# A change to a kernel

A Trainium2 kernel in Tile for eight cores. Each change is traced through the code before it is run; then its result is given, and at the end why.

## The inputs

From the reference program:

~~~python
kernel_name = 'mk_macaron_d1_jaxref_r8_84358b'
~~~

The reference program's inputs, by name, type and shape, before any split over the cores:

~~~text
L0_attn_x: bfloat16 [8, 512, 128]
L0_attn_wq: bfloat16 [128, 1024]
L0_attn_wk: bfloat16 [128, 1024]
L0_attn_wv: bfloat16 [128, 1024]
L0_attn_wo: bfloat16 [1024, 128]
L0_attn_ws1: bfloat16 [128, 32]
L0_attn_bs1: bfloat16 [32]
L0_attn_ws2: bfloat16 [32, 1]
L0_attn_bs2: bfloat16 [1]
L0_ffn_gate_w: bfloat16 [8, 128]
L0_ffn_wg: bfloat16 [8, 512, 128]
L0_ffn_wu: bfloat16 [8, 512, 128]
L0_ffn_wd: bfloat16 [8, 128, 512]
~~~

## The kernel

This version passes the check below. Parts that the changes do not touch are left out, as marked.

~~~python
from concourse import mybir
import concourse.bass as bass
BF = mybir.dt.bfloat16
F32 = mybir.dt.float32
U32 = mybir.dt.uint32
ACT = mybir.ActivationFunctionType
ALU = mybir.AluOpType
AX = mybir.AxisListType
EPS = 1e-5
SCALE = 0.125
NEG = -1.0e30
def input_shard_spec():
    return {"L0_attn_x": (("core_a", "core_b", "hbm"), None, None)}
class K:
    pass
PE, AC, DV, PL = "PE", "ACT", "DVE", "POOL"
TABLE = 1283
BIAS = {('D1', 0): 1500, ('D1', 1): -17500, ('E1', 0): 20000, ('E1', 1): -500, ('QKV', 0): 5500, ('QKV', 1): -2500, ('OUT', 0): 7500, ('OUT', 1): 12000, ('D2', 0): 13000, ('D2', 1): 12500, ('E2', 0): -1000, ('E2', 1): 29000, ('WIN', 0): 6000, ('WIN', 1): 4000, ('WIN', 2): 12000, ('WIN', 3): 12000, ('W', 0): 9000, ('W', 2): -10500}
DMA_T = 4
POOL_E = (1, 5)
ACT_G = (1, 3)
SLOTS = {"A": 2, "B": 4}
class Op:
    __slots__ = ("eng", "fn", "r", "w", "psum", "kind", "prio", "bias", "preds", "succs", "start", "end", "on", "idx", "rel")
class Sched:
    def __init__(self):
        self.ops, self.lastw, self.readers, self.tiles = [], {}, {}, {}
        self.bias = 0
    def add(self, eng, dur, fn, r=(), w=(), psum=None, kind=None, rel=0):
        op = Op()
        op.eng = dict(eng) if isinstance(eng, (list, tuple)) else {eng: dur}
        op.fn, op.r, op.w, op.psum, op.kind, op.rel = fn, list(r), list(w), psum, kind, rel
        op.preds, op.succs, op.idx, op.bias, op.start = {}, {}, len(self.ops), self.bias, None
        for key in op.r:
            if key in self.lastw:
                op.preds[self.lastw[key]] = 1
            self.readers.setdefault(key, []).append(op)
        for key in op.w:
            if key in self.lastw:
                op.preds[self.lastw[key]] = 1
            op.preds.update((q, 1) for q in self.readers.get(key, ()))
        for key in op.w:
            self.lastw[key] = op
            self.readers[key] = []
        op.preds.pop(op, None)
        for q in op.preds:
            q.succs[op] = 1
        for key in op.r + op.w:
            if isinstance(key, tuple) and key[0] == "ps":
                self.tiles.setdefault(key, []).append(op)
        self.ops.append(op)
        return op
    @staticmethod
    def lat(a, b):
        if a == b:
            return 0 if a == PE else 130
        return 200 if a == PE else 160
    def order(self):
        for op in reversed(self.ops):
            d = min(op.eng.values())
            op.prio = d + max((q.prio + 170 for q in op.succs), default=0)
        for op in self.ops:
            op.prio += op.bias
        free = {PE: 0, AC: 0, DV: 0, PL: 0}
        slots = {t: [0] * n for t, n in SLOTS.items()}
        held = {}
        table = None
        cols = {}
        TICK, COLS = 3413, 3060
        def pe_end(t, d, commit=False):
            while d > 0:
                n = int(t // TICK)
                slow = 1 if cols.get(n - 1, 0) >= COLS else 1.62
                room = (n + 1) * TICK - t
                step = min(room, d * slow)
                if commit:
                    cols[n] = cols.get(n, 0) + step / slow * 1.95
                t, d = t + step, d - step / slow
                if step == room:
                    t = (n + 1) * TICK
            return t
        left = {op.idx: len(op.preds) for op in self.ops}
        ready = [op for op in self.ops if not op.preds]
        done = []
        while ready:
            best = []
            for op in ready:
                if op.psum and not slots[op.psum[1]]:
                    continue
                for e, d in op.eng.items():
                    t = max(free[e], op.rel)
                    for q in op.preds:
                        t = max(t, q.end + self.lat(q.on, e))
                    if op.psum:
                        t = max(t, min(slots[op.psum[1]]) + 150)
                    x = TABLE if e == AC and op.kind and table and op.kind != table else 0
                    best.append((t + x, pe_end(t, d) if e == PE else t + x + d, op, e))
            if not best:
                raise RuntimeError("no PSUM slot left")
            t0 = min(b[0] for b in best)
            c = [b for b in best if b[0] <= t0 + 60]
            top = max(b[2].prio for b in c)
            c = [b for b in best if b[2] in [q[2] for q in c if q[2].prio == top]]
            t, end, op, e = min(c, key=lambda b: (b[1], b[0]))
            op.start, op.end, op.on = t, end, e
            free[e] = end
            if e == PE:
                pe_end(t, op.eng[PE], True)
            if e == AC and op.kind:
                table = op.kind
            if op.psum:
                sl = slots[op.psum[1]]
                sl.remove(min(sl))
                held[op.psum[0]] = op.psum[1]
            for key in dict.fromkeys(op.r + op.w):
                if key in held and all(q.start is not None for q in self.tiles[key]):
                    slots[held.pop(key)].append(max(q.end for q in self.tiles[key]))
            done.append(op)
            ready.remove(op)
# ... lines 120 to 123 left out
        assert len(done) == len(self.ops)
        return sorted(done, key=lambda op: (op.start, op.idx))
def pcopy(n, bf=False, sb=False):
    return ((AC, 52 + 0.833 * n), (DV, 65 + (0.52 if bf else 1.04) * n))
def consts(k):
    nc, p = k.nc, k.cp
    g = nc.gpsimd
    I32 = mybir.dt.int32
    k.mhalf = p.tile([128, 4], F32, name="mhalf")
    k.idf = p.tile([128, 128], F32, name="idf")
    k.idb = p.tile([128, 128], BF, name="idb")
    k.iota8 = p.tile([128, 8], F32, name="iota8")
    k.iota512 = p.tile([128, 512], mybir.dt.float16, name="iota512")
    k.base64 = p.tile([1, 16], BF, name="base64")
    k.ones1 = p.tile([1, 128], BF, name="ones1")
    k.tri = p.tile([128, 128], BF, name="tri")
    k.blk = p.tile([128, 4], BF, name="blk")
    k.onesf = p.tile([128, 1], F32, name="onesf")
    io = p.tile([128, 8], I32, name="io8i")
    ii = p.tile([128, 512], I32, name="io512i")
    i64 = p.tile([1, 16], I32, name="io64i")
    S = k.S
    def ms(t, v, key, d):
        S.add(((PL, d + 20), (DV, d + 5)), 0, lambda on: (nc.vector if on == DV else g).memset(t, v), w=[key], rel=900)
    def sel(t, key, d, **kw):
        S.add(PL, d, lambda on: g.affine_select(out=t, in_=t, compare_op=kw["op"], fill=0.0, pattern=kw["pattern"], base=kw.get("base", 0), channel_multiplier=kw["cm"]), w=[key], rel=1000)
    def iota(t, it, key, d, pat):
        S.add(PL, d, lambda on: g.iota(it, pat, base=0, channel_multiplier=0), w=[key + "i"], rel=1000)
        S.add(((PL, d + 50), (DV, d // 2 + 60)), 0, lambda on: cp(k, on, t, it), r=[key + "i"], w=[key])
    ms(k.idb[:], 1.0, "idb", 115)
    ms(k.idf[:], 1.0, "idf", 115)
# ... lines 155 to 167 left out
def load(k, ins):
    nc, p = k.nc, k.cp
    k.xb = p.tile([128, 4, 128], BF, name="xb")
    nc.sync.dma_start(out=k.xb[:].rearrange("p (a c) h -> p a (c h)", a=2), in_=ins["L0_attn_x"][0].rearrange("(a p c) h -> p a (c h)", a=2, p=128))
    k.gw = p.tile([8, 128], BF, name="gw")
    nc.scalar.dma_start(out=k.gw[:], in_=ins["L0_ffn_gate_w"][:, :])
    k.raw = {}
    for e in range(0, DMA_T, 2):
        for n in ("wg", "wu"):
            k.raw[n, e] = p.tile([128, 2, 4, 128], BF, name=f"{n}r{e}")
            nc.sync.dma_start(out=k.raw[n, e][:].rearrange("p e c h -> p e (c h)"), in_=ins["L0_ffn_" + n][e:e + 2].rearrange("e (p c) h -> p e (c h)", p=128))
        k.raw["wd", e] = p.tile([128, 2, 512], BF, name=f"wdr{e}")
        nc.sync.dma_start(out=k.raw["wd", e][:], in_=ins["L0_ffn_wd"][e:e + 2].rearrange("e d i -> d e i"))
    def tdma(e):
        tg, tu = (p.tile([128, 2, 512], BF, name=f"{n}T{e}") for n in ("wg", "wu"))
        td = [p.tile([128, 4, 128], BF, name=f"wdT{e + i}") for i in range(2)]
        for n, t in (("wg", tg), ("wu", tu)):
            nc.sync.dma_start_transpose(out=t[:].rearrange("h e i -> h (e i)"), in_=ins["L0_ffn_" + n][e:e + 2].rearrange("e i h -> (e i) h"))
        for i in range(2):
            nc.sync.dma_start_transpose(out=td[i][:], in_=ins["L0_ffn_wd"][e + i])
            k.wgT.append(tg[:, i])
            k.wuT.append(tu[:, i])
            k.wdT.append(td[i])
    k.tdma = tdma
    def attn_loads():
        for n in ("wk", "wq", "wv"):
            nc.sync.dma_start(out=getattr(k, n)[:], in_=ins["L0_attn_" + n][:, :])
        nc.sync.dma_start(out=k.wo[:], in_=ins["L0_attn_wo"].rearrange("(c p) d -> p c d", p=128))
    k.attn_loads = attn_loads
    for n in ("wk", "wq", "wv"):
        setattr(k, n, p.tile([128, 1024], BF, name=n))
    k.wo = p.tile([128, 8, 128], BF, name="wo")
    k.wgT, k.wuT, k.wdT = [], [], []
def cp(k, e, out, in_):
    if e == AC:
        k.nc.scalar.copy(out=out, in_=in_)
    elif e == DV:
        k.nc.vector.tensor_copy(out=out, in_=in_)
    else:
        k.nc.gpsimd.tensor_copy(out=out, in_=in_)
def mm(k, out, lhsT, rhs, start=True, stop=True):
    k.nc.tensor.matmul(out, lhsT, rhs, start=start, stop=stop)
def weights(k, e):
    nc, p, S = k.nc, k.cp, k.S
    T = k.T
    for i in range(3):
        ps = ("ps", "wT", e, i)
        name = f"wT{e}_{i}"
        T[name] = p.tile([128, 2, 4, 128], BF, name=name)
        def tr(on, i=i, ps=ps):
            t = T[ps] = k.pp.tile([128, 2, 4, 128], BF, name="wT_ps", tag="B")
            for n in range(2):
                for c in range(4):
                    if i < 2:
                        src = k.raw[("wg", "wu")[n], e][:, i, c, :]
                    else:
                        src = k.raw["wd", e][:, n, :].rearrange("d (p c) -> d c p", c=4)[:, c, :]
                    nc.tensor.transpose(t[:, n, c, :], src, k.idb[:])
        S.add(PE, 440, tr, r=["idb"], w=[ps], psum=(ps, "B"), rel=(4660, 4660, 5450)[i] + 1190 * e)
        S.add(pcopy(1024, True), 0, lambda on, ps=ps, name=name: cp(k, on, T[name][:].rearrange("p n c h -> p (n c h)"), T[ps][:].rearrange("p n c h -> p (n c h)")), r=[ps], w=[name])
    for i in range(2):
# ... lines 229 to 231 left out
def layernorm(k, x, xn, tag, tiles=(0, 1, 2, 3)):
# ... lines 233 to 235 left out
    st = p.tile([128, 4, 6], F32, name="ln_st")
    mv = p.tile([128, 4, 2], F32, name="ln_mv")
    rs = p.tile([128, 4], F32, name="ln_rs")
# ... lines 239 to 245 left out
def gate_prep(k):
    nc = k.nc
    k.gT = k.cp.tile([128, 8], F32, name="gT")
    def f(on):
        k.T["gp"] = k.pp.tile([128, 8], BF, name="gT_ps", tag="B")
        nc.tensor.transpose(k.T["gp"][:], k.gw[:], k.idb[0:8, 0:8])
    k.S.add(PE, 50, f, r=["idb"], w=[("ps", "gp")], psum=(("ps", "gp"), "B"), rel=2200)
    k.S.add(DV, 70, lambda on: nc.vector.tensor_copy(out=k.gT[:], in_=k.T["gp"][:]), r=[("ps", "gp")], w=["gT"])
def norm(k, x, xk, a, tag, outs):
    nc, p, S = k.nc, k.wp, k.S
    st = p.tile([128, 2, 6], F32, name="ln_st" + tag, bufs=2)
    mv = p.tile([128, 2, 2], F32, name="ln_mv" + tag, bufs=2)
    ve = p.tile([128, 2], F32, name="ln_ve" + tag, bufs=2)
    rs = p.tile([128, 2], F32, name="ln_rs" + tag, bufs=2)
    K_ = lambda n, c=0: (n, tag, id(st), c)
    for c in range(2):
        S.add(DV, 202, lambda on, c=c: nc.vector.bn_stats(out=st[:, c, :], in_=x[:, 2 * a + c, :]), r=[(xk, 2 * a + c)], w=[K_("st", c)], rel=2250)
    for c in range(2):
        S.add(DV, 75, lambda on, c=c: nc.vector.bn_aggr(out=mv[:, c, :], in_=st[:, c, :]), r=[K_("st", c)], w=[K_("mv", c)])
# ... lines 265 to 269 left out
def route(k, xn):
    nc, p = k.nc, k.wp
    tp = k.pp.tile([128, 512], F32, name="xnT_ps", tag="ps")
    for t in range(4):
        nc.tensor.transpose(tp[:, t * 128:(t + 1) * 128], xn[:, t, :], k.idf[:])
    xnT = p.tile([128, 512], F32, name="xnT")
    nc.vector.tensor_copy(out=xnT[:], in_=tp[:])
    xnTb = p.tile([128, 512], BF, name="xnTb")
    nc.scalar.copy(out=xnTb[:], in_=tp[:])
    lp = k.pp.tile([128, 4, 8], F32, name="lg_ps", tag="ps")
    for t in range(4):
        nc.tensor.matmul(lp[:, t, :], xnT[:, t * 128:(t + 1) * 128], k.gT[:], start=True, stop=True)
    lg = p.tile([128, 4, 8], F32, name="lg")
    nc.vector.tensor_copy(out=lg[:], in_=lp[:])
    mx = p.tile([128, 4, 8], F32, name="mx")
    ix = p.tile([128, 4, 8], U32, name="ix")
# ... lines 286 to 288 left out
    ixf = p.tile([128, 2, 4], F32, name="ixf")
    nc.vector.tensor_copy(out=ixf[:], in_=ix[:, :, 0:2].rearrange("p t k -> p k t"))
    d = p.tile([128, 4], F32, name="d12")
    nc.vector.tensor_tensor(out=d[:], in0=mx[:, :, 0], in1=mx[:, :, 1], op=ALU.subtract)
    th = p.tile([128, 4], F32, name="th")
    nc.scalar.activation(th[:], d[:], ACT.Tanh, scale=0.5)
    pr = p.tile([128, 2, 4], F32, name="pr")
    nc.vector.tensor_scalar(out=pr[:, 0, :], in0=th[:], scalar1=0.5, scalar2=0.5, op0=ALU.mult, op1=ALU.add)
    nc.vector.tensor_scalar(out=pr[:, 1, :], in0=th[:], scalar1=-0.5, scalar2=0.5, op0=ALU.mult, op1=ALU.add)
    oh = p.tile([128, 2, 4, 8], F32, name="oh")
    for j in range(2):
        nc.vector.tensor_tensor(out=oh[:, j], in0=k.iota8[:].unsqueeze(1).to_broadcast([128, 4, 8]), in1=ixf[:, j, :].unsqueeze(2).to_broadcast([128, 4, 8]), op=ALU.is_equal)
    cw2 = p.tile([128, 2, 4, 8], F32, name="cw2")
    for j in range(2):
        nc.vector.tensor_tensor(out=cw2[:, j], in0=oh[:, j], in1=pr[:, j, :].unsqueeze(2).to_broadcast([128, 4, 8]), op=ALU.mult)
    cw = p.tile([128, 4, 8], F32, name="cw")
    nc.vector.tensor_tensor(out=cw[:], in0=cw2[:, 0], in1=cw2[:, 1], op=ALU.add)
    return cw, xnTb
def ffn_dense(k, x, xo):
    nc, p = k.nc, k.wp
    xn = p.tile([128, 4, 128], F32, name="xn")
    layernorm(k, x, xn, "f")
    cw, xnT = route(k, xn)
    acc = p.tile([128, 4, 128], F32, name="acc")
    nc.vector.memset(acc[:], 0.0)
    for e in range(8):
        hid = p.tile([128, 4, 512], BF, name="hid")
        for c in range(4):
            g = k.pp.tile([128, 512], F32, name="g", tag="ps")
            u = k.pp.tile([128, 512], F32, name="u", tag="ps")
            nc.tensor.matmul(g[:], k.wgT[e][:, c * 128:(c + 1) * 128], xnT[:], start=True, stop=True)
            nc.tensor.matmul(u[:], k.wuT[e][:, c * 128:(c + 1) * 128], xnT[:], start=True, stop=True)
            sg = p.tile([128, 512], BF, name="sg")
            nc.scalar.activation(sg[:], g[:], ACT.Silu)
            nc.vector.tensor_tensor(out=hid[:, c, :], in0=sg[:], in1=u[:], op=ALU.mult)
        y = k.pp.tile([128, 4, 128], F32, name="y", tag="ps")
# ... lines 325 to 330 left out
def attn_full(k, x, xo):
    nc, p = k.nc, k.wp
    k.maskqk = p.tile([128, 128], BF, name="maskqk")
    nc.gpsimd.memset(k.maskqk[:], 0.0)
    nc.gpsimd.affine_select(out=k.maskqk[:], in_=k.maskqk[:], pattern=[[-1, 128]], compare_op=ALU.is_ge, fill=NEG, base=0, channel_multiplier=1)
    xn = p.tile([128, 4, 128], BF, name="xnb")
    layernorm(k, x, xn, "a")
    tp = k.pp.tile([128, 512], BF, name="xaT_ps", tag="tp")
    for t in range(4):
        nc.tensor.transpose(tp[:, t * 128:(t + 1) * 128], xn[:, t, :], k.idb[:])
    xT = p.tile([128, 512], BF, name="xaT")
    nc.vector.tensor_copy(out=xT[:].rearrange("d (a p c) -> d a c p", a=2, c=2), in_=tp[:].rearrange("d (a c p) -> d a c p", a=2, c=2))
    qT = p.tile([128, 8, 512], BF, name="qT")
    kT = p.tile([128, 8, 512], BF, name="kT")
    for c in range(8):
        qp = k.pp.tile([128, 512], F32, name="qp", tag="ps")
        nc.tensor.matmul(qp[:], k.wq[:, c * 128:(c + 1) * 128], xT[:], start=True, stop=True)
        nc.scalar.activation(qT[:, c, :], qp[:], ACT.Copy, scale=SCALE)
        kp = k.pp.tile([128, 512], F32, name="kp", tag="ps")
        nc.tensor.matmul(kp[:], k.wk[:, c * 128:(c + 1) * 128], xT[:], start=True, stop=True)
        nc.vector.tensor_copy(out=kT[:, c, :], in_=kp[:])
    v = p.tile([128, 4, 1024], BF, name="v")
    for t in range(4):
        for hh in range(2):
            vp = k.pp.tile([128, 512], F32, name="vp", tag="ps")
            nc.tensor.matmul(vp[:], xT[:, t * 128:(t + 1) * 128], k.wv[:, hh * 512:(hh + 1) * 512], start=True, stop=True)
            nc.scalar.copy(out=v[:, t, hh * 512:(hh + 1) * 512], in_=vp[:])
    oT = p.tile([128, 8, 512], BF, name="oTr")
    for w in range(4):
        q0 = w * 128
        ob = p.tile([128, 1024], BF, name="ob")
        for h4 in range(4):
            sl = k.pp.tile([128, 4, 128], F32, name="sl", tag="ps")
            sg = k.pp.tile([128, 4, 32], F32, name="sgl", tag="ps")
# ... lines 365 to 372 left out
            s = p.tile([128, 4, 160], F32, name="s")
            nc.vector.tensor_tensor(out=s[:, :, 0:128], in0=sl[:], in1=k.maskqk[:].unsqueeze(1).to_broadcast([128, 4, 128]), op=ALU.add)
            nc.vector.tensor_copy(out=s[:, :, 128:160], in_=sg[:])
            m = p.tile([128, 4, 2], F32, name="m")
# ... lines 377 to 381 left out
            sm = p.tile([128, 4, 2], F32, name="sm")
# ... lines 383 to 385 left out
            pb = p.tile([128, 4, 160], BF, name="pb")
            nc.vector.tensor_tensor(out=pb[:, :, 0:128], in0=s[:, :, 0:128], in1=sm[:, :, 0:1].to_broadcast([128, 4, 128]), op=ALU.mult)
            nc.vector.tensor_tensor(out=pb[:, :, 128:160], in0=s[:, :, 128:160], in1=sm[:, :, 1:2].to_broadcast([128, 4, 32]), op=ALU.mult)
            pl = k.pp.tile([128, 4, 128], BF, name="pl", tag="tp")
            pg = k.pp.tile([32, 4, 128], BF, name="pg", tag="tp")
# ... lines 391 to 394 left out
            plT = p.tile([128, 4, 128], BF, name="plT")
            nc.vector.tensor_copy(out=plT[:], in_=pl[:])
            pgT = p.tile([32, 4, 128], BF, name="pgT")
            nc.scalar.copy(out=pgT[:], in_=pg[:])
            o = k.pp.tile([128, 4, 64], F32, name="o", tag="ps")
            o2 = k.pp.tile([128, 4, 64], F32, name="o2", tag="ps")
# ... lines 401 to 406 left out
            of = p.tile([128, 4, 64], F32, name="of")
            nc.vector.tensor_copy(out=of[:], in_=o[:])
            nc.vector.tensor_tensor(out=ob[:].rearrange("p (c r d) -> p c r d", c=8, r=2)[:, (h4 // 2) * 4:(h4 // 2) * 4 + 4, h4 % 2, :], in0=of[:], in1=o2[:], op=ALU.add)
        ot = k.pp.tile([128, 8, 128], BF, name="ot", tag="tp")
# ... lines 411 to 413 left out
    for t in range(4):
        yp = k.pp.tile([128, 128], F32, name="yp", tag="ps")
# ... lines 416 to 418 left out
def tile_cols(ap, t):
    return ap.rearrange("d (a p c) -> d a c p", a=2, c=2)[:, t // 2, t % 2, :]
def gather_out(k, y, outs):
    nc = k.nc
    every = k.cp.tile([128, 8, 512], BF, name="every")
    with k.tc.collective(replica_groups=[list(range(8))], shared_outs=[every[:]], sems=1) as cc:
        (recv,) = cc.sems
        for sig in cc.barrier_signals:
            k.tc.add_manual_dep(sig, k.late.ins.name, mybir.DependencyInfo(mybir.DependencyClass.NoSync, mybir.DependencyReason.DATA), reason="after the weights' transposes")
        cc.remote_dma_broadcast_einops(every[:], y, remote_sem=recv, repeat="R p f -> S p R f")
        cc.wait_inc(recv, 16, acquire=[every[:]])
    for r in range(8):
        [nc.sync, nc.scalar][r % 2].dma_start(out=outs[0][r].rearrange("(a p c) h -> p a (c h)", a=2, p=128), in_=every[:, r, :].rearrange("p (a f) -> p a f", a=2))
def dispatch(k, f, x, xk, a):
    nc, p, S, T = k.nc, k.wp, k.S, k.T
    t2 = lambda shape, dt, name: p.tile(shape, dt, name=name, bufs=2)
    xn, xnb = t2([128, 2, 128], F32, "xn"), t2([128, 2, 128], BF, "xnfb")
    Q = lambda *n: (f, a) + n
# ... lines 437 to 440 left out
    ps = ("ps", "xnT", f, a)
    def tr(on):
        T[ps] = k.pp.tile([128, 256], F32, name="xnT_ps", tag="B")
        for c in range(2):
            nc.tensor.transpose(T[ps][:, c * 128:(c + 1) * 128], xn[:, c, :], k.idf[:])
    S.add(PE, 260, tr, r=xn2 + ["idf"], w=[ps], psum=(ps, "B"))
    S.add(pcopy(256), 0, lambda on: cp(k, on, xnT[:], T[ps][:]), r=[ps], w=[Q("xnT")])
    pl = ("ps", "lp", f, a)
    def lg(on):
        T[pl] = k.pp.tile([128, 2, 8], F32, name="lg_ps", tag="B")
        for c in range(2):
            mm(k, T[pl][:, c, :], xnT[:, c * 128:(c + 1) * 128], k.gT[:])
    S.add(PE, 140, lg, r=[Q("xnT"), "gT"], w=[pl], psum=(pl, "B"))
    mx, ix = t2([128, 2, 8], F32, "mx"), t2([128, 2, 8], U32, "ix")
    for c in range(2):
        S.add(DV, 77, lambda on, c=c: nc.vector.max(out=mx[:, c, :], in_=T[pl][:, c, :]), r=[pl], w=[Q("mx", c)])
    for c in range(2):
        S.add(DV, 77, lambda on, c=c: nc.vector.max_index(out=ix[:, c, :], in_max=mx[:, c, :], in_values=T[pl][:, c, :]), r=[pl, Q("mx", c)], w=[Q("ix", c)])
    mx2, ix2 = [Q("mx", 0), Q("mx", 1)], [Q("ix", 0), Q("ix", 1)]
    d, th, pr = t2([128, 2], F32, "d12"), t2([128, 2], F32, "th"), t2([128, 2, 2], F32, "pr")
    S.add(PL, 147, lambda on: nc.gpsimd.tensor_tensor(out=d[:], in0=mx[:, :, 0], in1=mx[:, :, 1], op=ALU.subtract), r=mx2, w=[Q("d")])
    S.add(AC, 95, lambda on: nc.scalar.activation(th[:], d[:], ACT.Tanh, scale=0.5), r=[Q("d")], w=[Q("th")])
    S.add(PL, 152, lambda on: nc.gpsimd.tensor_scalar(out=pr[:, :, 0], in0=th[:], scalar1=0.5, scalar2=0.5, op0=ALU.mult, op1=ALU.add), r=[Q("th")], w=[Q("pr", 0)])
    S.add(PL, 152, lambda on: nc.gpsimd.tensor_scalar(out=pr[:, :, 1], in0=th[:], scalar1=-0.5, scalar2=0.5, op0=ALU.mult, op1=ALU.add), r=[Q("th")], w=[Q("pr", 1)])
    oh, ohs = t2([128, 2, 2, 8], F32, "oh"), t2([128, 2, 8], BF, "ohs")
    S.add(DV, 102, lambda on: nc.vector.tensor_tensor(out=oh[:], in0=k.iota8[:].unsqueeze(1).unsqueeze(1).to_broadcast([128, 2, 2, 8]), in1=ix[:, :, 0:2].unsqueeze(3).to_broadcast([128, 2, 2, 8]), op=ALU.is_equal), r=ix2 + ["iota8"], w=[Q("oh")])
    S.add(DV, 85, lambda on: nc.vector.tensor_tensor(out=ohs[:], in0=oh[:, :, 0, :], in1=oh[:, :, 1, :], op=ALU.add), r=[Q("oh")], w=[Q("ohs")])
    pk = ("ps", "rank", f, a)
    def rank(on):
        rp = T[pk] = k.pp.tile([128, 2, 8], F32, name="rank_ps", tag="B")
        rpf = rp[:].rearrange("p c e -> p (c e)")
        mm(k, rpf, k.ones1[:], k.base64[:], True, False)
        mm(k, rpf, k.tri[:], ohs[:].rearrange("p c e -> p (c e)"), False, True)
    S.add(PE, 140, rank, r=[Q("ohs"), "tri", "base64", "ones1"], w=[pk], psum=(pk, "B"))
    rr, sl = t2([128, 2, 2, 8], F32, "rr"), t2([128, 2, 2], F32, "slot")
    S.add(DV, 102, lambda on: nc.vector.tensor_tensor(out=rr[:], in0=oh[:], in1=T[pk][:].unsqueeze(2).to_broadcast([128, 2, 2, 8]), op=ALU.mult), r=[Q("oh"), pk], w=[Q("rr")])
    S.add(DV, 102, lambda on: nc.vector.tensor_reduce(out=sl[:], in_=rr[:], axis=AX.X, op=ALU.add), r=[Q("rr")], w=[Q("sl")])
    P, Pw = t2([128, 2, 512], BF, "P"), t2([128, 2, 512], BF, "Pw")
    W = t2([128, 2, 2, 512], BF, "W")
    xgT = t2([128, 8, 2, 64], BF, "xgT")
    for c in range(2):
        for j in range(2):
            S.add(DV, 323, lambda on, c=c, j=j: nc.vector.tensor_scalar(out=W[:, c, j, :], in0=k.iota512[:], scalar1=sl[:, c, j:j + 1], scalar2=pr[:, c, j:j + 1], op0=ALU.is_equal, op1=ALU.mult), r=[Q("sl"), Q("pr", j), "iota512"], w=[Q("W", c, j)])
        S.add(DV, 335, lambda on, c=c: nc.vector.tensor_tensor(out=Pw[:, c, :], in0=W[:, c, 0, :], in1=W[:, c, 1, :], op=ALU.add), r=[Q("W", c, 0), Q("W", c, 1)], w=[Q("Pw", c)])
        S.add(DV, 202, lambda on, c=c: nc.vector.tensor_scalar(out=P[:, c, :], in0=Pw[:, c, :], scalar1=0.0, scalar2=None, op0=ALU.is_gt), r=[Q("Pw", c)], w=[Q("P", c)])
        pg = ("ps", "xg", f, a, c)
        def gather(on, c=c, pg=pg):
            T[pg] = k.pp.tile([128, 8, 64], F32, name="xg_ps", tag="B")
            mm(k, T[pg][:].rearrange("p e s -> p (e s)"), xnb[:, c, :], P[:, c, :])
        S.add(PE, 300, gather, r=[Q("P", c), Q("xnb")], w=[pg], psum=(pg, "B"))
        S.add(pcopy(512), 0, lambda on, c=c, pg=pg: cp(k, on, xgT[:, :, c, :], T[pg][:]), r=[pg], w=[Q("xgT", c)])
    S.add(DV, 73, lambda on: nc.vector.scalar_tensor_tensor(out=k.rank[:, f, a, :].rearrange("p (c j) -> p c j", c=2), in0=ix[:, :, 0:2], scalar=-64.0, in1=sl[:], op0=ALU.mult, op1=ALU.add), r=ix2 + [Q("sl")], w=[("rank", f, a)])
    PwT = t2([128, 8, 128], BF, "PwT")
    pt = ("ps", "pwT", f, a)
    def wt(on):
        T[pt] = k.pp.tile([128, 8, 128], BF, name="pwT_ps", tag="B")
        for e in range(8):
            for c in range(2):
                nc.tensor.transpose(T[pt][c * 64:(c + 1) * 64, e, :], Pw[:, c, e * 64:(e + 1) * 64], k.idb[:])
    b = S.bias
    S.bias = b - 4000
    S.add(PE, 520, wt, r=[Q("Pw", 0), Q("Pw", 1)], w=[pt], psum=(pt, "B"))
    S.add(pcopy(1024, True), 0, lambda on: cp(k, on, PwT[:], T[pt][:]), r=[pt], w=[Q("PwT")])
    S.bias = b
    return {"xgT": xgT, "PwT": PwT, "ysb": t2([128, 8, 128], BF, "ysb"), "Q": Q}
def experts(k, f, a, H):
    nc, p, S, T, Q = k.nc, k.wp, k.S, k.T, H["Q"]
    for e in range(8):
        xs = H["xgT"][:, e, :, :].rearrange("h c s -> h (c s)")
        pg, py = ("ps", "gu", f, a, e), ("ps", "y", f, a, e // 4)
        def gate(on, n, e=e, pg=pg, xs=xs):
            if n == 0:
                T[pg] = k.pp.tile([128, 2, 512], F32, name="gu", tag="A")
            w = (k.wgT, k.wuT)[n]
            for ci in range(4):
                mm(k, T[pg][:, n, ci * 128:(ci + 1) * 128], w[e][:, ci * 128:(ci + 1) * 128], xs)
        wk, wdk = f"wT{e // 2 * 2}_{e % 2}", f"wT{e // 2 * 2}_2"
        rel = 0 if e < DMA_T else 13500 + 5600 * ((e - DMA_T) // 2)
        xk = [Q("xgT", 0), Q("xgT", 1), wk]
        S.add(PE, 264, lambda on, gate=gate: gate(on, 0), r=xk, w=[pg + ("g",), pg], psum=(pg, "A"), rel=rel)
        S.add(PE, 264, lambda on, gate=gate: gate(on, 1), r=xk + [pg + ("g",)], w=[pg + ("u",), pg])
        sg = p.tile([128, 512], BF, name="sg", bufs=8)
        hid = p.tile([128, 4, 128], BF, name="hidf", bufs=8)
        S.add(AC, 478, lambda on, pg=pg, sg=sg: nc.scalar.activation(sg[:], T[pg][:, 0, :], ACT.Silu), r=[pg + ("g",), pg], w=[Q("sg", e)], kind="silu")
        if e in POOL_E:
            us = p.tile([128, 512], BF, name="us", bufs=4)
            S.add(AC, 478, lambda on, pg=pg, us=us: nc.scalar.copy(out=us[:], in_=T[pg][:, 1, :]), r=[pg + ("u",), pg], w=[Q("us", e)])
            S.add(PL, 1107, lambda on, sg=sg, hid=hid, us=us: nc.gpsimd.tensor_tensor(out=hid[:].rearrange("p a b -> p (a b)"), in0=sg[:], in1=us[:], op=ALU.mult), r=[Q("sg", e), Q("us", e)], w=[Q("hid", e)])
        else:
            S.add(DV, 602, lambda on, pg=pg, sg=sg, hid=hid: nc.vector.tensor_tensor(out=hid[:].rearrange("p a b -> p (a b)"), in0=sg[:], in1=T[pg][:, 1, :], op=ALU.mult), r=[Q("sg", e), pg + ("u",), pg], w=[Q("hid", e)])
        def down(on, e=e, py=py, hid=hid):
            if e % 4 == 0:
                T[py] = k.pp.tile([128, 4, 128], F32, name="yf", tag="B")
            for ci in range(4):
                mm(k, T[py][:, e % 4, :], hid[:, ci, :], k.wdT[e][:, ci, :], ci == 0, ci == 3)
        S.add(PE, 264, down, r=[Q("hid", e), wdk] + ([py + ("a",)] if e % 4 else []), w=[py + (e % 4,)] + ([py, py + ("a",)] if e % 4 == 0 else []), psum=(py, "B") if e % 4 == 0 else None)
        if e % 4 == 3:
            S.add(pcopy(512), 0, lambda on, e=e, py=py: cp(k, on, H["ysb"][:, e - 3:e + 1, :], T[py][:]), r=[py] + [py + (i,) for i in range(4)], w=[Q("ysb", e // 4)])
def combine(k, f, x, xk, xo, xok, a, H):
    nc, S, T, Q = k.nc, k.S, k.T, H["Q"]
    po = ("ps", "of", f, a)
    def comb(on, half):
        if half == 0:
            T[po] = k.pp.tile([128, 2, 512], F32, name="of", tag="A")
        for e in range(4 * half, 4 * half + 4):
            for c in range(2):
                mm(k, T[po][:, c, 0:128], H["PwT"][c * 64:(c + 1) * 64, e, :], H["ysb"][c * 64:(c + 1) * 64, e, :], e == 0, e == 7)
    S.add(PE, 560, lambda on: (comb(on, 0), comb(on, 1)), r=[Q("PwT"), Q("ysb", 0), Q("ysb", 1)], w=[po], psum=(po, "A"))
    for c in range(2):
        t = 2 * a + c
        S.add(DV, 202, lambda on, c=c, t=t: nc.vector.scalar_tensor_tensor(out=xo[:, t, :], in0=T[po][:, c, 0:128], scalar=0.5, in1=x[:, t, :], op0=ALU.mult, op1=ALU.add), r=[po, (xk, t)], w=[(xok, t)])
class Attn:
    def __init__(self, k):
        nc, p, S = k.nc, k.cp, k.S
        self.k = k
        self.xT = p.tile([128, 512], BF, name="xaTf")
        self.qT = p.tile([128, 8, 512], BF, name="qTf")
        self.kT = p.tile([128, 8, 512], BF, name="kTf")
        self.vg = p.tile([128, 4, 4, 65], BF, name="vg")
        self.v = p.tile([128, 4, 16, 65], BF, name="vf")
        self.pg = p.tile([128, 4, 512], BF, name="pgf")
        self.oT = p.tile([128, 8, 512], BF, name="oTf")
        S.add(PL, 900, lambda on: nc.gpsimd.memset(self.vg[:], 0.0), w=["vg0"], r=["blk"])
        S.add(PL, 136, lambda on: nc.gpsimd.tensor_copy(out=self.vg[:, :, :, 64], in_=k.blk[:].unsqueeze(1).to_broadcast([128, 4, 4])), r=["blk"], w=["vg0"])
        S.add(PL, 283, lambda on: nc.gpsimd.memset(self.v[:, :, :, 64:65], 1.0), w=["v1"], r=["blk"])
    def qkv(self, x, xk, a):
        k = self.k
        nc, p, S, T = k.nc, k.wp, k.S, k.T
        h0 = a * 256
        xn = p.tile([128, 2, 128], BF, name="xnb", bufs=2)
        norm(k, x, xk, a, f"a{a}", [(xn, ("xnb", a))])
        pt = ("ps", "xaT", a)
        xT, qT, kT = self.xT[:, h0:h0 + 256], self.qT, self.kT
        def tr(on):
            T[pt] = k.pp.tile([128, 256], BF, name="xaT_ps", tag="B")
            for c in range(2):
                nc.tensor.transpose(T[pt][:, c * 128:(c + 1) * 128], xn[:, c, :], k.idb[:])
        S.add(PE, 140, tr, r=[(("xnb", a), 0), (("xnb", a), 1), "idb"], w=[pt], psum=(pt, "B"))
        S.add(DV, 331, lambda on: nc.vector.tensor_copy(out=xT.rearrange("d (p c) -> d c p", c=2), in_=T[pt][:].rearrange("d (c p) -> d c p", c=2)), r=[pt], w=[("xaT", a)])
        for c in range(0, 8, 2):
            pk = ("ps", "qk", a, c)
            def qk(on, c=c, pk=pk):
                T[pk] = k.pp.tile([128, 2, 2, 256], F32, name="qkp", tag="A")
                for n, w in enumerate((k.wk, k.wq)):
                    for i in range(2):
                        mm(k, T[pk][:, n, i, :], w[:, (c + i) * 128:(c + i + 1) * 128], xT)
            S.add(PE, 540, qk, r=[("xaT", a)], w=[pk], psum=(pk, "A"))
            S.add(pcopy(512), 0, lambda on, c=c, pk=pk: cp(k, on, kT[:, c:c + 2, h0:h0 + 256], T[pk][:, 0]), r=[pk], w=[("kT", a, c)])
            S.add(pcopy(512), 0, lambda on, c=c, pk=pk: cp(k, on, qT[:, c:c + 2, h0:h0 + 256], T[pk][:, 1]), r=[pk], w=[("qT", a, c)])
        if a == 0:
            x32 = p.tile([128, 4, 32], BF, name="x32")
            S.add(PL, 230, lambda on: nc.gpsimd.tensor_copy(out=x32[:], in_=xT[:, 0:32].unsqueeze(1).to_broadcast([128, 4, 32])), r=[("xaT", 0)], w=["x32"])
            for hh in range(2):
                pv = ("ps", "vg", hh)
                def vgm(on, hh=hh, pv=pv):
                    T[pv] = k.pp.tile([128, 512], F32, name="vp", tag="B")
                    mm(k, T[pv][:], x32[:].rearrange("p a b -> p (a b)"), k.wv[:, hh * 512:(hh + 1) * 512])
                S.add(PE, 265, vgm, r=["x32"], w=[pv], psum=(pv, "B"))
                for j in range(4):
                    S.add(((AC, 159), (DV, 198)), 0, lambda on, hh=hh, j=j, pv=pv: cp(k, on, self.vg[32 * j:32 * j + 32, 2 * hh:2 * hh + 2, j, 0:64], T[pv][32 * j:32 * j + 32, :].rearrange("p (g j d) -> p g j d", g=2, j=4)[:, :, j, :]), r=[pv, "vg0"], w=[("vg", hh, j)])
        for c in range(2):
            t = 2 * a + c
            pv = ("ps", "v", t)
            def vm(on, c=c, pv=pv):
                T[pv] = k.pp.tile([128, 16, 64], F32, name="vp2", tag="A")
                for hh in range(2):
                    mm(k, T[pv][:, hh * 8:hh * 8 + 8, :].rearrange("p h d -> p (h d)"), xT[:, c * 128:(c + 1) * 128], k.wv[:, hh * 512:(hh + 1) * 512])
            S.add(PE, 530, vm, r=[("xaT", a)], w=[pv], psum=(pv, "A"))
            for hh in range(2):
                S.add(pcopy(512), 0, lambda on, t=t, pv=pv, hh=hh: cp(k, on, self.v[:, t, 8 * hh:8 * hh + 8, 0:64], T[pv][:, 8 * hh:8 * hh + 8]), r=[pv, "v1"], w=[("v", t, hh)])
        psg = ("ps", "sg", a)
        def gsc(on):
            T[psg] = k.pp.tile([128, 4, 256], F32, name="sgp", tag="A")
            for g in range(4):
                for j in range(4):
                    h = 4 * g + j
                    c, r = h // 2, (h % 2) * 64
                    mm(k, T[psg][32 * j:32 * j + 32, g, :], kT[r:r + 64, c, 0:32], qT[r:r + 64, c, h0:h0 + 256])
        S.add(PE, 500, gsc, r=[("kT", 0, c) for c in range(0, 8, 2)] + [("qT", a, c) for c in range(0, 8, 2)], w=[psg], psum=(psg, "A"))
        S.add(AC, 904, lambda on: nc.scalar.activation(self.pg[:, :, h0:h0 + 256], T[psg][:], ACT.Exp, scale=SCALE), r=[psg], w=[("pg", a)], kind="exp")
    def window(self, w):
        k = self.k
        nc, p, S, T = k.nc, k.wp, k.S, k.T
        kT, qT, v, a = self.kT, self.qT, self.v, w // 2
        q0 = w * 128
        pl = p.tile([128, 2, 2, 4, 128], BF, name="plf", bufs=2)
        for hh in range(2):
            ps = ("ps", "s", w, hh)
            def sc(on, hh=hh, ps=ps):
                T[ps] = k.pp.tile([128, 2, 4, 128], F32, name="sp", tag="A")
                for i in range(4):
                    for r in range(2):
                        c = hh * 4 + i
                        mm(k, T[ps][:, r, i, :], kT[r * 64:r * 64 + 64, c, q0:q0 + 128], qT[r * 64:r * 64 + 64, c, q0:q0 + 128])
            S.add(PE, 280, sc, r=[(n, a, c) for n in ("kT", "qT") for c in (4 * hh, 4 * hh + 2)], w=[ps], psum=(ps, "A"))
            S.add(AC, 904, lambda on, hh=hh, ps=ps: nc.scalar.activation(pl[:, hh], T[ps][:], ACT.Exp, scale=SCALE), r=[ps], w=[("pl0", w, hh)], kind="exp")
            S.add(PL, 1033, lambda on, hh=hh: nc.gpsimd.affine_select(out=pl[:, hh], in_=pl[:, hh], pattern=[[0, 8], [1, 128]], compare_op=ALU.is_ge, fill=0.0, base=0, channel_multiplier=-1), r=[("pl0", w, hh)], w=[("pl", w, hh)])
        ob = p.tile([128, 4, 2, 4, 64], BF, name="obf", bufs=2)
        for g in range(4):
            po = ("ps", "ol", w, g)
            def pv(on, g=g, po=po):
                T[po] = k.pp.tile([128, 2, 512], F32, name="ol", tag="A")
                mm(k, T[po][:, 1, 0:260], self.pg[:, g, q0:q0 + 128], self.vg[:, g, :, :].rearrange("p a b -> p (a b)"))
                for j in range(4):
                    h = 4 * g + j
                    mm(k, T[po][:, 0, 65 * j:65 * j + 65], pl[:, h // 8, h % 2, (h % 8) // 2, :], v[:, w, h, :])
            S.add(PE, 350, pv, r=[("pl", w, g // 2), ("v", w, g // 2), ("pg", a), "v1"] + [("vg", g // 2, j) for j in range(4)], w=[po], psum=(po, "A"))
            rec = k.rec[:, w, g, :, :]
            ov = lambda po=po: T[po][:, :, 0:260].rearrange("p n (j d) -> p n j d", j=4)
            S.add(DV, 115, lambda on, rec=rec, ov=ov: nc.vector.reciprocal(out=rec, in_=ov()[:, :, :, 64]), r=[po], w=[("rec", w, g)])
            if g in ACT_G:
                S.add(DV, 330, lambda on, g=g, rec=rec, ov=ov: nc.vector.tensor_tensor(out=ob[:, g, 0], in0=ov()[:, 0, :, 0:64], in1=rec[:, 0].unsqueeze(2).to_broadcast([128, 4, 64]), op=ALU.mult), r=[po, ("rec", w, g)], w=[("ob", w, g, 0)])
                def gn(on, g=g, rec=rec, ov=ov):
                    for j in range(4):
                        nc.scalar.activation(ob[:, g, 1, j, :], ov()[:, 1, j, 0:64], ACT.Copy, scale=rec[:, 1, j:j + 1])
                S.add(AC, 420, gn, r=[po, ("rec", w, g)], w=[("ob", w, g, 1)])
            else:
                S.add(DV, 602, lambda on, g=g, rec=rec, ov=ov: nc.vector.tensor_tensor(out=ob[:, g], in0=ov()[:, :, :, 0:64], in1=rec.unsqueeze(3).to_broadcast([128, 2, 4, 64]), op=ALU.mult), r=[po, ("rec", w, g)], w=[("ob", w, g, 0), ("ob", w, g, 1)])
        for hh in range(2):
            pt = ("ps", "ot", w, hh)
            def tr(on, hh=hh, pt=pt):
                T[pt] = k.pp.tile([128, 4, 128], F32, name="otp", tag="B")
                for i in range(4):
                    c = 4 * hh + i
                    for n in range(2):
                        mm(k, T[pt][:, i, :], ob[:, c // 2, n, 2 * (c % 2):2 * (c % 2) + 2, :].rearrange("p a b -> p (a b)"), k.idb[:], n == 0, n == 1)
            S.add(PE, 530, tr, r=[("ob", w, 2 * hh + i, n) for i in range(2) for n in range(2)], w=[pt], psum=(pt, "B"))
            S.add(pcopy(512), 0, lambda on, hh=hh, pt=pt: cp(k, on, self.oT[:, 4 * hh:4 * hh + 4, q0:q0 + 128], T[pt][:]), r=[pt], w=[("oT", w, hh)])
    def out(self, x, xk, xo, xok, a):
        k = self.k
        T, S = k.T, k.S
        for t in (2 * a, 2 * a + 1):
            py = ("ps", "yp", t)
            def pr(on, t=t, py=py):
                T[py] = k.pp.tile([128, 128], F32, name="yp", tag="B")
                for c in range(8):
                    mm(k, T[py][:], tile_cols(self.oT[:, c, :], t), k.wo[:, c, :], c == 0, c == 7)
            S.add(PE, 530, pr, r=[("oT", w, hh) for w in (2 * a, 2 * a + 1) for hh in range(2)], w=[py], psum=(py, "B"))
            S.add(DV, 202, lambda on, t=t, py=py: k.nc.vector.tensor_tensor(out=xo[:, t, :], in0=T[py][:], in1=x[:, t, :], op=ALU.add), r=[py, (xk, t)], w=[(xok, t)])
def unsafe_flag(k):
    nc, p = k.nc, k.cp
    rec = k.rec[:].rearrange("p a b c d -> p (a b c d)")
    cl = p.tile([128, 128], F32, name="cl")
    nc.vector.tensor_scalar(out=cl[:], in0=rec, scalar1=1.0e-30, scalar2=1.0e30, op0=ALU.max, op1=ALU.min)
    ok = p.tile([128, 128], F32, name="ok")
    nc.vector.tensor_tensor(out=ok[:], in0=cl[:], in1=rec, op=ALU.is_equal)
    st = p.tile([128, 2], F32, name="flst")
    nc.vector.tensor_reduce(out=st[:, 0:1], in_=ok[:], axis=AX.X, op=ALU.min)
    nc.vector.tensor_reduce(out=st[:, 1:2], in_=k.rank[:].rearrange("p a b c -> p (a b c)"), axis=AX.X, op=ALU.max)
    nc.vector.tensor_scalar(out=st[:, 1:2], in0=st[:, 1:2], scalar1=63.5, scalar2=None, op0=ALU.is_gt)
    bad = p.tile([128, 1], F32, name="bad")
    nc.vector.tensor_scalar(out=st[:, 0:1], in0=st[:, 0:1], scalar1=0.5, scalar2=None, op0=ALU.is_lt)
    nc.vector.tensor_tensor(out=bad[:], in0=st[:, 0:1], in1=st[:, 1:2], op=ALU.add)
    bp = k.pp.tile([1, 1], F32, name="badp", tag="B")
    nc.tensor.matmul(bp[:], bad[:], k.onesf[:], start=True, stop=True)
    fl = p.tile([1, 1], mybir.dt.int32, name="fl")
    nc.vector.tensor_scalar(out=fl[:], in0=bp[:], scalar1=0.5, scalar2=None, op0=ALU.is_gt)
    return fl
def kernel(tc, ins, outs):
# ... lines 700 to 702 left out
    with tc.sbuf_pool(name="cp", bufs=1) as k.cp:
        y = k.cp.tile([128, 4, 128], BF, name="yout")
        x1 = k.cp.tile([128, 4, 128], F32, name="x1")
        x2 = k.cp.tile([128, 4, 128], F32, name="x2")
        k.rank = k.cp.tile([128, 2, 2, 4], F32, name="rank")
        k.rec = k.cp.tile([128, 4, 4, 2, 4], F32, name="rec")
        load(k, ins)
        with tc.sbuf_pool(name="wp", bufs=2) as k.wp, tc.psum_pool(name="pp", bufs=1) as pp:
            class PP:
                def tile(self, shape, dt, name, tag):
                    return pp.tile(shape, dt, name=name, tag=tag, bufs=2 if tag == "A" else 4)
            k.pp = PP()
            S = k.S = Sched()
            k.T = {}
            consts(k)
            st = lambda n, a: setattr(S, "bias", BIAS.get((n, a), 0))
            gate_prep(k)
            H = {}
            for a in range(2):
                st("D1", a)
                H[0, a] = dispatch(k, 0, k.xb, "x0", a)
            for e in range(0, DMA_T, 2):
# ... lines 725 to 730 left out
            for a in range(2):
                st("E1", a)
                experts(k, 0, a, H[0, a])
                combine(k, 0, k.xb, "x0", x1, "x1", a, H[0, a])
                st("QKV", a)
                at.qkv(x1, "x1", a)
                st("WIN", 2 * a)
                at.window(2 * a)
                st("WIN", 2 * a + 1)
                at.window(2 * a + 1)
                st("OUT", a)
                at.out(x1, "x1", x2, "x2", a)
                st("D2", a)
                H[1, a] = dispatch(k, 1, x2, "x2", a)
                st("E2", a)
                experts(k, 1, a, H[1, a])
                combine(k, 1, x2, "x2", y, "y", a, H[1, a])
            ops = S.order()
            E = mybir.EngineType
            with tc.manual_schedule(engines={E.PE, E.Activation, E.DVE, E.Pool}):
                for op in ops:
                    r = op.fn(op.on)
# ... lines 753 to 756 left out
        with tc.If(v != 0, preferred_fallthrough_block=False):
            with tc.sbuf_pool(name="rwp", bufs=1) as k.wp, tc.psum_pool(name="rpp", bufs=1) as pp2:
                class PR:
                    def tile(self, shape, dt, name, tag):
                        return pp2.tile(shape, dt, name=name, tag=tag, bufs=6 if tag == "ps" else 2)
                k.pp = PR()
                x0 = k.wp.tile([128, 4, 128], F32, name="x0")
# ... lines 764 to 769 left out
~~~

## The check

Each version is built for the chip and then run in the instruction-level simulator with its race detector on. The run must end, and the outputs must be finite and agree with the reference within bounds. A version can fail by a data race, a semaphore race, a deadlock, NaN or inf, wrong values, a read of memory that it has not written, or a refusal by the build. The simulator fills memory that was never written with NaN and refuses most reads of bytes that still belong to an earlier tile. Tile gives a tile its slot at its first write; tiles of one tag take their slots in the order in which the code first writes them, while other ready work may be reordered; a deadlock over slots is found when the kernel is built.

## Change 1, to the kernel above

~~~diff
--- before.py
+++ after.py
@@ -15,10 +15,11 @@
     pass
 PE, AC, DV, PL = "PE", "ACT", "DVE", "POOL"
 TABLE = 1283
-BIAS = {('D1', 0): 1500, ('D1', 1): -17500, ('E1', 0): 20000, ('E1', 1): -500, ('QKV', 0): 5500, ('QKV', 1): -2500, ('OUT', 0): 7500, ('OUT', 1): 12000, ('D2', 0): 13000, ('D2', 1): 12500, ('E2', 0): -1000, ('E2', 1): 29000, ('WIN', 0): 6000, ('WIN', 1): 4000, ('WIN', 2): 12000, ('WIN', 3): 12000, ('W', 0): 9000, ('W', 2): -10500}
+BIAS = {('D1', 0): 16000, ('D1', 1): -9000, ('E1', 0): 53500, ('E1', 1): 500, ('QKV', 0): 6500, ('QKV', 1): -26000, ('OUT', 0): -11000, ('OUT', 1): -1000, ('D2', 0): 13500, ('D2', 1): 500, ('E2', 0): 1500, ('E2', 1): 73000, ('WIN', 0): 5000, ('WIN', 1): 4000, ('WIN', 2): 4500, ('WIN', 3): 0, ('W', 0): 7000, ('W', 2): -56000}
 DMA_T = 4
+PEN = 0
 POOL_E = (1, 5)
-ACT_G = (1, 3)
+ACT_G = ()
 SLOTS = {"A": 2, "B": 4}
 class Op:
     __slots__ = ("eng", "fn", "r", "w", "psum", "kind", "prio", "bias", "preds", "succs", "start", "end", "on", "idx", "rel")
@@ -101,7 +102,7 @@
             c = [b for b in best if b[0] <= t0 + 60]
             top = max(b[2].prio for b in c)
             c = [b for b in best if b[2] in [q[2] for q in c if q[2].prio == top]]
-            t, end, op, e = min(c, key=lambda b: (b[1], b[0]))
+            t, end, op, e = min(c, key=lambda b: (b[1] + (PEN if b[3] == DV else 0), b[0]))
             op.start, op.end, op.on = t, end, e
             free[e] = end
             if e == PE:
@@ -578,15 +579,14 @@
         S.add(PE, 140, tr, r=[(("xnb", a), 0), (("xnb", a), 1), "idb"], w=[pt], psum=(pt, "B"))
         S.add(DV, 331, lambda on: nc.vector.tensor_copy(out=xT.rearrange("d (p c) -> d c p", c=2), in_=T[pt][:].rearrange("d (c p) -> d c p", c=2)), r=[pt], w=[("xaT", a)])
         for c in range(0, 8, 2):
-            pk = ("ps", "qk", a, c)
-            def qk(on, c=c, pk=pk):
-                T[pk] = k.pp.tile([128, 2, 2, 256], F32, name="qkp", tag="A")
-                for n, w in enumerate((k.wk, k.wq)):
+            for n, w, dst in (("kT", k.wk, kT), ("qT", k.wq, qT)):
+                pk = ("ps", n, a, c)
+                def qk(on, c=c, pk=pk, w=w):
+                    T[pk] = k.pp.tile([128, 2, 256], F32, name="qkp", tag="B")
                     for i in range(2):
-                        mm(k, T[pk][:, n, i, :], w[:, (c + i) * 128:(c + i + 1) * 128], xT)
-            S.add(PE, 540, qk, r=[("xaT", a)], w=[pk], psum=(pk, "A"))
-            S.add(pcopy(512), 0, lambda on, c=c, pk=pk: cp(k, on, kT[:, c:c + 2, h0:h0 + 256], T[pk][:, 0]), r=[pk], w=[("kT", a, c)])
-            S.add(pcopy(512), 0, lambda on, c=c, pk=pk: cp(k, on, qT[:, c:c + 2, h0:h0 + 256], T[pk][:, 1]), r=[pk], w=[("qT", a, c)])
+                        mm(k, T[pk][:, i, :], w[:, (c + i) * 128:(c + i + 1) * 128], xT)
+                S.add(PE, 264, qk, r=[("xaT", a)], w=[pk], psum=(pk, "B"))
+                S.add(pcopy(512), 0, lambda on, c=c, pk=pk, dst=dst: cp(k, on, dst[:, c:c + 2, h0:h0 + 256], T[pk][:]), r=[pk], w=[(n, a, c)])
         if a == 0:
             x32 = p.tile([128, 4, 32], BF, name="x32")
             S.add(PL, 230, lambda on: nc.gpsimd.tensor_copy(out=x32[:], in_=xT[:, 0:32].unsqueeze(1).to_broadcast([128, 4, 32])), r=[("xaT", 0)], w=["x32"])
@@ -596,18 +596,19 @@
                     T[pv] = k.pp.tile([128, 512], F32, name="vp", tag="B")
                     mm(k, T[pv][:], x32[:].rearrange("p a b -> p (a b)"), k.wv[:, hh * 512:(hh + 1) * 512])
                 S.add(PE, 265, vgm, r=["x32"], w=[pv], psum=(pv, "B"))
-                for j in range(4):
-                    S.add(((AC, 159), (DV, 198)), 0, lambda on, hh=hh, j=j, pv=pv: cp(k, on, self.vg[32 * j:32 * j + 32, 2 * hh:2 * hh + 2, j, 0:64], T[pv][32 * j:32 * j + 32, :].rearrange("p (g j d) -> p g j d", g=2, j=4)[:, :, j, :]), r=[pv, "vg0"], w=[("vg", hh, j)])
+                def vgc(on, hh=hh, pv=pv):
+                    for j in range(4):
+                        cp(k, on, self.vg[32 * j:32 * j + 32, 2 * hh:2 * hh + 2, j, 0:64], T[pv][32 * j:32 * j + 32, :].rearrange("p (g j d) -> p g j d", g=2, j=4)[:, :, j, :])
+                S.add(((AC, 636), (DV, 792)), 0, vgc, r=[pv, "vg0"], w=[("vg", hh)])
         for c in range(2):
             t = 2 * a + c
-            pv = ("ps", "v", t)
-            def vm(on, c=c, pv=pv):
-                T[pv] = k.pp.tile([128, 16, 64], F32, name="vp2", tag="A")
-                for hh in range(2):
-                    mm(k, T[pv][:, hh * 8:hh * 8 + 8, :].rearrange("p h d -> p (h d)"), xT[:, c * 128:(c + 1) * 128], k.wv[:, hh * 512:(hh + 1) * 512])
-            S.add(PE, 530, vm, r=[("xaT", a)], w=[pv], psum=(pv, "A"))
             for hh in range(2):
-                S.add(pcopy(512), 0, lambda on, t=t, pv=pv, hh=hh: cp(k, on, self.v[:, t, 8 * hh:8 * hh + 8, 0:64], T[pv][:, 8 * hh:8 * hh + 8]), r=[pv, "v1"], w=[("v", t, hh)])
+                pv = ("ps", "v", t, hh)
+                def vm(on, c=c, pv=pv, hh=hh):
+                    T[pv] = k.pp.tile([128, 8, 64], F32, name="vp2", tag="B")
+                    mm(k, T[pv][:].rearrange("p h d -> p (h d)"), xT[:, c * 128:(c + 1) * 128], k.wv[:, hh * 512:(hh + 1) * 512])
+                S.add(PE, 264, vm, r=[("xaT", a)], w=[pv], psum=(pv, "B"))
+                S.add(pcopy(512), 0, lambda on, t=t, pv=pv, hh=hh: cp(k, on, self.v[:, t, 8 * hh:8 * hh + 8, 0:64], T[pv][:]), r=[pv, "v1"], w=[("v", t, hh)])
         psg = ("ps", "sg", a)
         def gsc(on):
             T[psg] = k.pp.tile([128, 4, 256], F32, name="sgp", tag="A")
@@ -623,7 +624,7 @@
         nc, p, S, T = k.nc, k.wp, k.S, k.T
         kT, qT, v, a = self.kT, self.qT, self.v, w // 2
         q0 = w * 128
-        pl = p.tile([128, 2, 2, 4, 128], BF, name="plf", bufs=2)
+        pl = p.tile([128, 2, 2, 4, 128], BF, name="plf", bufs=4)
         for hh in range(2):
             ps = ("ps", "s", w, hh)
             def sc(on, hh=hh, ps=ps):
@@ -635,7 +636,7 @@
             S.add(PE, 280, sc, r=[(n, a, c) for n in ("kT", "qT") for c in (4 * hh, 4 * hh + 2)], w=[ps], psum=(ps, "A"))
             S.add(AC, 904, lambda on, hh=hh, ps=ps: nc.scalar.activation(pl[:, hh], T[ps][:], ACT.Exp, scale=SCALE), r=[ps], w=[("pl0", w, hh)], kind="exp")
             S.add(PL, 1033, lambda on, hh=hh: nc.gpsimd.affine_select(out=pl[:, hh], in_=pl[:, hh], pattern=[[0, 8], [1, 128]], compare_op=ALU.is_ge, fill=0.0, base=0, channel_multiplier=-1), r=[("pl0", w, hh)], w=[("pl", w, hh)])
-        ob = p.tile([128, 4, 2, 4, 64], BF, name="obf", bufs=2)
+        ob = p.tile([128, 4, 2, 4, 64], BF, name="obf", bufs=4)
         for g in range(4):
             po = ("ps", "ol", w, g)
             def pv(on, g=g, po=po):
@@ -644,7 +645,7 @@
                 for j in range(4):
                     h = 4 * g + j
                     mm(k, T[po][:, 0, 65 * j:65 * j + 65], pl[:, h // 8, h % 2, (h % 8) // 2, :], v[:, w, h, :])
-            S.add(PE, 350, pv, r=[("pl", w, g // 2), ("v", w, g // 2), ("pg", a), "v1"] + [("vg", g // 2, j) for j in range(4)], w=[po], psum=(po, "A"))
+            S.add(PE, 350, pv, r=[("pl", w, g // 2), ("v", w, g // 2), ("pg", a), "v1"] + [("vg", g // 2)], w=[po], psum=(po, "A"))
             rec = k.rec[:, w, g, :, :]
             ov = lambda po=po: T[po][:, :, 0:260].rearrange("p n (j d) -> p n j d", j=4)
             S.add(DV, 115, lambda on, rec=rec, ov=ov: nc.vector.reciprocal(out=rec, in_=ov()[:, :, :, 64]), r=[po], w=[("rec", w, g)])
~~~

### Trace

1. Hunks in order.
 - `BIAS`, `PEN = 0` and `ACT_G = ()`: emission order and the normalise path.
 - `min(c, key=...)`: the engine choice.
 - q/k projections: tag A `[128,2,2,256]` becomes two tag B tiles `[128,2,256]`, under new keys `("ps", n, a, c)`.
 - `vgc`: four copies become one op, with key `("vg", hh)`.
 - `vm`: tag A `[128,16,64]` becomes two tag B `[128,8,64]`, with key `("ps","v",t,hh)`.
 - `plf` and `obf`: bufs go from 2 to 4.
 - `pv` reads `("vg", g // 2)`.

2. PSUM space. Tag A is bounded by `[128,2,512]` F32, 4096 B or two banks, times 2, which is 4 banks. Tag B is four banks. The new `qkp` is 2·256·4 = 2048 B and the new `vp2` is 8·64·4 = 2048 B, one bank each. The total stays at 8, and `SLOTS = {"A": 2, "B": 4}` still matches the `PP` class. The narrower matmul outputs are 256 and 512 columns, each within one bank.

3. Could the second matmul in a `qkp` bank spoil the first? `mm` defaults to `start=True, stop=True`. For i=0, columns 0..255 are written; for i=1, columns 256..511, with a start that clears the bank's bits. The Trainium skill's PSUM page says that clearing touches bits and not data, and neither half is accumulated onto later. The first half survives.

4. Late binding in the q/k loop. For c=0, n="kT": `qk(on, c=c, pk=pk, w=w)` binds the weight, and the copy lambda binds `c`, `pk` and `dst`. The slice is `dst[:, 0:2, h0:h0+256]`, `[128,2,256]`, equal to `T[pk][:]`. A middle trip, c=4 with "qT", uses weight columns 512..767 and writes `qT[:,4:6]`. The last, c=6, uses columns 768..1023 and writes `qT[:,6:8]`. The written keys `(n, a, c)` become `("kT",a,c)` and `("qT",a,c)`, exactly those that `gsc` and `sc` read. `xT`, `h0`, `kT` and `qT` are not rebound inside `qkv`.

5. `vm`. For a=0, c=0, hh=0: the weight slice is `k.wv[:, 0:512]`, and the copy goes to `self.v[:,0,0:8,0:64]`. For hh=1: columns 512..1023 go to heads 8..15. The last, a=1, c=1, gives t=3. `pv` and `hh` are default arguments in both closures. The output key `("v", t, hh)` is what `pv` in `window` reads as `("v", w, g // 2)`: heads 4g..4g+3 lie in half g//2. The ones column at index 64 keeps its own key "v1", and the copy still reads "v1".

6. `vgc`. The four copies cover partitions 32j..32j+31 and column block j, the same slices as before, all on `on`, with `hh` and `pv` bound. Is every reader of the old key moved? The old keys were `("vg", hh, j)`, and their one printed reader is the `PE, 350` op, now reading `("vg", g // 2)`. The memset and the blk column both write "vg0", which `vgc` reads, so both are emitted earlier. PSUM is a legal source for ACT and DVE, the only two choices; Pool is not offered.

7. `ACT_G = ()`. Every g now takes the branch that g=0 and 2 took: in0 is `[128,2,4,64]`, in1 is `rec` broadcast to `[128,2,4,64]`, and out is `ob[:, g]`, `[128,2,4,64]`. The op has one PSUM tensor input (`ov`) and one SBUF input (`rec`), so the limit of one PSUM input on VectorE holds. It writes both `("ob", w, g, 0)` and `("ob", w, g, 1)`, which `tr` waits for.

8. `PEN` is 0, so the sort key equals the old one; `b[3]` is the engine in `(t, end, op, e)`.

9. SBUF growth: each `plf` and each `obf` tile is 2048·2 = 4096 B, so two more of each add 16384 B. A rough total: `cp` about 106 KB (attention 40096, expert weights and raw 36864, projections 8192, `every` 8192, the rest smaller); `wp` about 34880 for dispatch, 20480 for `sg`/`hidf`/`us`, 32768 for `plf`/`obf`, and a few KB more. That is near 198,000 B, some 15,000 below the limit of about 208 KiB. Left-out lines could add small tiles, but hardly that much. `rwp` opens after `wp` has closed.

10. Can the new order read before it writes? `order` starts an op at or after `q.end + lat` of each predecessor and sorts by `(op.start, op.idx)`; durations are positive, so producers are emitted first whatever `BIAS` holds. The semaphores come from the framework, which tracks the actual accesses.

11. Can PSUM slots deadlock now that tag B carries more? An A holder (`gu`, `sgp`, `sp`, `ol`, `of`) is drained by ACT or DVE ops that need no new B slot. A B holder such as `yf` waits for later `hid`, hence for A slots, which always return, and for `wT2_2`, which needs a B slot itself. Could four `yf` tiles hold all B slots while `('W', 2): -56000` starves that transpose? The four would need `yf` for e=4 in both halves, whose gates have rel 13500, while the last W transpose has rel 5450+2380 = 7830. Selection takes the earliest start within 60 ns before priority, so a PE gap in those 5.6 µs admits it. A reused slot requires all accessors of the old tile to have ended 150 earlier, so they are emitted before the new first write.

12. SBUF slots are not modelled by `Sched`. `plf` and `obf` now have one slot for each of the four windows, so reordering windows cannot wait there. `dispatch` tiles have bufs=2 for four calls; call (1,0) follows x2, which follows `combine` of (0,0), so its main tiles are finished. The exception is the successor-less `("rank", f, a)` op, reading `ix` and `sl`. Could it be emitted after the `ix` of (1,0) on DVE? It has low priority but is ready long before, and the 60 ns rule gives it the first DVE gap; its D1 biases rise from 1500 and -17500 to 16000 and -9000. `sg` (8) is bounded mostly by two live `gu` tiles, and `us` (4) by four f=0 uses before f=1. No full cycle appears, though the exact order cannot be computed here.

13. Left out: the lines after the op call in `kernel` and part of `order`. The new functions return None, as the old `qk` and `vm` did.

14. Weighing: shapes, keys, banks and closures all close. The riskiest new access is the q/k traffic through tag B, closed by `psum=(pk, "B")` together with the slot-release test in `order`. The residual risk is a slot cycle from the new `BIAS` order. The forecast is a pass.

Verdict before the run: it passes the check (chance of passing: 88 in 100).

### Result

The version passed the check.

## Why change 1 passed

A near version deadlocked:

~~~text
concourse.bass_interp.DeadlockException: Deadlock detected!
Tile plf_310 (needed by I-1047, InstActivation from kernel.py::636) is waiting for a slot of tag 'plf' (without tag= or offset=, a tile's tag is its name) of pool 'wp' (bufs=2); all of that tag's slots are held by plf_243, plf_245.
Tile sp_1063 (needed by I-1064, InstMatmult from kernel.py::209) is waiting for a slot of tag 'A' of pool 'pp' (bufs=2); all of that tag's slots are held by sp_1029, sp_1048.
If the tiles on a line above must be live at the same time, raise bufs= for their tag or give some of them another tag.
[cut]
~~~

From that version to this one:

~~~diff
--- before.py
+++ after.py
@@ -16,6 +16,7 @@
 PE, AC, DV, PL = "PE", "ACT", "DVE", "POOL"
 TABLE = 1283
-BIAS = {('D1', 0): 1500, ('D1', 1): -17500, ('E1', 0): 20000, ('E1', 1): -500, ('QKV', 0): 5500, ('QKV', 1): -2500, ('OUT', 0): 7500, ('OUT', 1): 12000, ('D2', 0): 13000, ('D2', 1): 12500, ('E2', 0): -1000, ('E2', 1): 29000, ('WIN', 0): 6000, ('WIN', 1): 4000, ('WIN', 2): 12000, ('WIN', 3): 12000, ('W', 0): 9000, ('W', 2): -10500}
+BIAS = {('D1', 0): 16000, ('D1', 1): -9000, ('E1', 0): 53500, ('E1', 1): 500, ('QKV', 0): 6500, ('QKV', 1): -26000, ('OUT', 0): -11000, ('OUT', 1): -1000, ('D2', 0): 13500, ('D2', 1): 500, ('E2', 0): 1500, ('E2', 1): 73000, ('WIN', 0): 5000, ('WIN', 1): 4000, ('WIN', 2): 4500, ('WIN', 3): 0, ('W', 0): 7000, ('W', 2): -56000}
 DMA_T = 4
+PEN = 0
 POOL_E = (1, 5)
 ACT_G = ()
@@ -67,5 +68,5 @@
         table = None
         cols = {}
-        TICK, COLS = 3413, -1
+        TICK, COLS = 3413, 3060
         def pe_end(t, d, commit=False):
             while d > 0:
@@ -102,5 +103,5 @@
             top = max(b[2].prio for b in c)
             c = [b for b in best if b[2] in [q[2] for q in c if q[2].prio == top]]
-            t, end, op, e = min(c, key=lambda b: (b[1], b[0]))
+            t, end, op, e = min(c, key=lambda b: (b[1] + (PEN if b[3] == DV else 0), b[0]))
             op.start, op.end, op.on = t, end, e
             free[e] = end
@@ -624,5 +625,5 @@
         kT, qT, v, a = self.kT, self.qT, self.v, w // 2
         q0 = w * 128
-        pl = p.tile([128, 2, 2, 4, 128], BF, name="plf", bufs=2)
+        pl = p.tile([128, 2, 2, 4, 128], BF, name="plf", bufs=4)
         for hh in range(2):
             ps = ("ps", "s", w, hh)
@@ -636,5 +637,5 @@
             S.add(AC, 904, lambda on, hh=hh, ps=ps: nc.scalar.activation(pl[:, hh], T[ps][:], ACT.Exp, scale=SCALE), r=[ps], w=[("pl0", w, hh)], kind="exp")
             S.add(PL, 1033, lambda on, hh=hh: nc.gpsimd.affine_select(out=pl[:, hh], in_=pl[:, hh], pattern=[[0, 8], [1, 128]], compare_op=ALU.is_ge, fill=0.0, base=0, channel_multiplier=-1), r=[("pl0", w, hh)], w=[("pl", w, hh)])
-        ob = p.tile([128, 4, 2, 4, 64], BF, name="obf", bufs=2)
+        ob = p.tile([128, 4, 2, 4, 64], BF, name="obf", bufs=4)
         for g in range(4):
             po = ("ps", "ol", w, g)
~~~

The easiest place to break is `plf`. `Sched` models PSUM slots through `SLOTS`, but no SBUF slots, and `tc.manual_schedule` covers PE, Activation, DVE and Pool. Nothing in the printed lines of `order` therefore stops a later window's exp from being placed ahead of the work that frees an earlier `pl`.

`window` is called four times, and each call allocates one `plf` tile. With `bufs=4` every window has its own slot, so no exp waits for one.

The near version had `bufs=2`. Its message shows I-1047, an activation, needing `plf_310` while `plf_243` and `plf_245` held both slots. It also shows I-1064, a matmul, needing `sp_1063` while `sp_1029` and `sp_1048` held both A slots. Likely I-1047 is a third window's exp reading `sp_1029`, and the older windows' `pv` matmuls, which read the held `plf` tiles, stand behind I-1064 on PE. ACT then waits for PE and PE for ACT. The message is cut, so that pairing is likely only.

`BIAS`, `COLS` and the slots of `obf` differ too, and the first two set the order. The first kernel also had `bufs=2` and passed; there only its emission order can have protected it. `bufs=4` alone with the near version's `BIAS` and `COLS` is not run. The rule, that a tile waits for a free slot of its tag, is stated by the message.

On a chip. No chip run of this version is shown, and a pass in the simulator leaves that open.

The trace in hindsight. The forecast was right. Step 12 decided it: "`plf` and `obf` now have one slot for each of the four windows" is, for `plf`, what the near version lacked at the wait its message reports; the printed part of the message does not name `obf`. Steps 9, 12 and 13 leaned partly on left-out lines or estimates, step 12 most in "bounded mostly by two live `gu` tiles", which is a guess; the eight `hidf` slots were not traced. Its "four f=0 uses before f=1" is not forced either: no printed dependency makes the experts of (1,0) wait for those of (0,1). The pass settles for this build the doubts of steps 11 and 12 about a slot cycle under the new `BIAS`, and the left-out lines of step 13; it does not show how close any order came to one.

To carry over. When priorities reorder a manually scheduled kernel whose scheduler models only PSUM slots, check each SBUF tag for as many slots as tiles the new order can keep live. Follow every slot wait through the in-order engines to the instruction that frees the slot.
